# A change to a kernel

A Trainium2 kernel in raw Bass. Each change is traced through the code before it is run; then its result is given, and at the end why.

## The inputs

From the reference program:

~~~python
kernel_name = 'mk_gnn_resnorm_d4_gnn_r8_a47b42'
~~~

The reference program's inputs, by name, type and shape:

~~~text
x: float32 [6250, 96]
src: int32 [106250]
dst: int32 [106250]
edge_attr_17: float32 [106250, 17]
edge_attr_32: float32 [106250, 32]
L0_gnn_W1_msg: float32 [96, 96]
L0_gnn_W1_edge: float32 [32, 96]
L0_gnn_W1_root: float32 [96, 96]
L0_gnn_b1: float32 [96]
L0_gnn_W2_msg: float32 [96, 96]
L0_gnn_W2_edge: float32 [32, 96]
L0_gnn_W2_root: float32 [96, 96]
L0_gnn_b2: float32 [96]
L1_gnn_W1: float32 [96, 17]
L1_gnn_b1: float32 [96]
L1_gnn_W2: float32 [96, 96]
L1_gnn_b2: float32 [96]
L1_gnn_Ws: float32 [96, 96]
L1_gnn_bs: float32 [96]
L1_gnn_Wn: float32 [96, 96]
L1_gnn_bn: float32 [96]
L3_gnn_weight: float32 [96, 96]
L3_gnn_bias: float32 [96]
~~~

## The kernel

This version passes the check below. Parts that the changes do not touch are left out, as marked.

~~~python
from contextlib import ExitStack
import concourse.bass as bass
from concourse import mybir
F32 = mybir.dt.float32
BF16 = mybir.dt.bfloat16
I32 = mybir.dt.int32
ALU = mybir.AluOpType
ACT = mybir.ActivationFunctionType
AX = mybir.AxisListType
N, E, D = 6250, 106250, 96
DE32 = 32
COPIES = (0, 64, 96)
PART_AT = (0, 64, 96)
P = 128
QT = 4
Q = QT * P
CT = 4 * QT
CHUNK = CT * P
PAIRS = -(-E // (2 * CHUNK))
EP = PAIRS * 2 * CHUNK
TILES = EP // P
QUARTERS = 8 * PAIRS
GT = 5
GROUPS = 10
GPAIRS = GROUPS // 2
NT = GT * GROUPS
NP = NT * P
GN = GT * P
# ... lines 29 to 34 stand in the diff
PASSES = 6
EDGE32, EDGE17, PLAIN = "edge32", "edge17", "plain"
# ... lines 37 to 49 stand in the diff
    out_v = out.rearrange("(t p) f -> p t f", p=P)
    bn_dim = nc.vector.BN_STATS_DIM
    ctx = ExitStack()
    with ctx:
        def sb(name, shape, dt=F32):
            return ctx.enter_context(nc.sbuf_tensor(name, shape, dt))
        def sem(name):
            return ctx.enter_context(nc.semaphore(name))
        src_ix = sb("src_ix", [P, 2, CT], I32)
        gath = sb("gath", [P, 2, CT, D])
        ea = sb("ea", [P, 2, CHUNK])
# ... lines 61 to 64 left out
        msg = sb("msg", [P, 2, QT * D])
        hid = sb("hid", [D + 1, 2, Q])
        scan = sb("scan", [D, 2, CHUNK])
        back = sb("back", [P, 2, CT * D])
        hot_lo = sb("hot_lo", [P, 2, QT, P], BF16)
        hot_hi = sb("hot_hi", [P, 2, QT, NT], BF16)
        x_sb = sb("x_sb", [P, NT, D])
        r_sb = sb("r_sb", [P, NT, D])
# ... lines 73 to 83 left out
        end_ix = sb("end_ix", [P, 2, GT], I32)
        ends = sb("ends", [P, NT], I32)
        ids = sb("ids", [P, 2, TILES], I32)
        part = sb("part", [P, TILES], I32)
        lo = {k: sb(f"lo_{k}", [P, TILES], BF16) for k in ("dst", "src")}
        hi = {k: sb(f"hi_{k}", [P, TILES], BF16) for k in ("dst", "src")}
        flag = sb("flag", [P, TILES])
        keep_s = sb("keep_s", [P, TILES], BF16)
        keep_m = sb("keep_m", [P, TILES], BF16)
        deg = sb("deg", [P, NT])
        below = sb("below", [P, NT])
        tile_sum = sb("tile_sum", [P, NT])
        has = sb("has", [P, NT])
        norms = sb("norms", [P, 2, NT])
        roots = sb("roots", [P, 2, NT])
        dis, inn = norms[:, 0, :], norms[:, 1, :]
        dis2 = sb("dis2", [P, NT])
        outn = sb("outn", [P, NT])
        ident = sb("ident", [P, P])
        upper = sb("upper", [P, P])
        ones = sb("ones", [P, P])
# ... lines 105 to 110 stand in the diff
                 ("msg2", w_l0_msg2), ("root2", w_l0_root2), ("edge2", w_l0_edge2),
                 ("edge_in_b", b_edge_in), ("edge_out", w_edge_out),
                 ("self", w_self), ("neigh", w_neigh), ("l3", w_l3)]
        for name, ap in loads:
            W[name] = sb(f"w_{name}", list(ap.shape))
        banks = ctx.enter_context(nc.psum_tensor("banks", [P, 8, 512], F32))
        back_ps = [banks[:, b, 0:QT * D] for b in (0, 1)]
        w_ps = [banks[:, b, 0:QT * D] for b in (2, 3)]
        turn_ps = [banks[0:D, b, :] for b in (4, 5)]
# ... lines 120 to 128 stand in the diff
        s_seq = sem("s_seq")
        s_const = sem("s_const")
        s_split = sem("s_split")
        s_keep_made = sem("s_keep_made")
        s_keep_out = sem("s_keep_out")
        s_x = sem("s_x")
        s_ix = [sem(f"s_ix{b}") for b in (0, 1)]
        s_ea = [sem(f"s_ea{b}") for b in (0, 1)]
# ... lines 137 to 143 left out
        s_w_parts = sem("s_w_parts")
        s_w = sem("s_w")
        s_msg = sem("s_msg")
        s_turn = sem("s_turn")
        s_scan = sem("s_scan")
        s_back = sem("s_back")
# ... lines 150 to 176 stand in the diff
                pair(i, False, False)
            pair(PAIRS - 1, False, True)
        def over_groups(eng, *stages):
            def step(i, b, known):
                for stage, lag in stages:
                    g = 2 * i + b - lag if known else None
                    if not known or 0 <= g < GROUPS:
# ... lines 184 to 186 left out
            with eng.Fori(2, GPAIRS) as i:
                step(i, 0, False)
                step(i, 1, False)
            for s in range(GROUPS, GROUPS + max(lag for _, lag in stages)):
# ... lines 191 to 193 left out
        def of_group(table, i, b):
            return table[:, bass.ds((2 * i + b) * GT, GT), :]
        def spread(table, i, b):
            return table[:, bass.ds((2 * i + b) * GT, GT)].unsqueeze(2).to_broadcast([P, GT, D])
        block = ctx.enter_context(nc.Block())
        @block.sync
        def _(sp):
            for name, ap in loads:
                sp.dma_start(W[name][:, :], ap).then_inc(s_weights if name in FIRST_USED else s_more_weights, 16)
            def load_x_t(i, b, first):
                if not first:
                    sp.wait_ge(s_mm[0], 2 * i + b - 1)
                sp.dma_start(node_t[0:D, b, :], x_t[:, bass.ds((2 * i + b) * GN, GN)]).then_inc(s_nt_in[b], 16)
            def store_y(n, table):
                def group(i, b, first):
                    sp.wait_ge(s_y[n], 2 * i + b + 1)
                    sp.dma_start(of_group(table, i, b), y[:, b, :, :]).then_inc(s_table[n][b], 16)
                return group
# ... lines 212 to 217 stand in the diff
            sp.wait_ge(s_keep_out, 32)
            for p in range(PASSES):
                edge_src = {EDGE32: ea32_t, EDGE17: ea17_t}.get(KIND[p])
                keep_d = keep_max_d if IS_MAX[p] else keep_sum_d
                def loads_of_pair(i, first, last):
                    for b in (0, 1):
                        q = 8 * i + 4 * b
# ... lines 225 to 231 stand in the diff
                                if KIND[p] == EDGE17:
                                    sp.wait_ge(s_hid_ps, q - 4)
# ... lines 234 to 243 stand in the diff
                if p == 0:
                    over_groups(sp, (store_y(n, tables_v[1]), 0))
                elif p == 1:
                    def store_node(i, b, first):
                        sp.wait_ge(s_node[n], 2 * i + b + 1)
                        sp.dma_start(of_group(tables_v[2], i, b), node[:, b, :, :]).then_inc(s_table[n][b], 16)
                    over_groups(sp, (store_node, 0))
                elif p < 5:
                    def store_r(i, b, first):
                        sp.wait_ge(s_y[n], 2 * i + b + 1)
                        sp.dma_start(of_group(tables_v[p + 1], i, b), of_group(r_sb, i, b)).then_inc(s_table[n][b], 16)
                    over_groups(sp, (store_r, 0))
                else:
                    over_groups(sp, (store_y(n, out_v), 0))
            for b in (0, 1):
                sp.wait_ge(s_table[PASSES][b], 16 * GPAIRS)
        @block.gpsimd
        def _(pool):
            pool.memset(ident[:, :], 1.0)
            pool.memset(upper[:, :], 1.0)
            pool.memset(ones[:, :], 1.0)
            pool.memset(zero_row[:, :], 0.0)
            pool.iota(iota_i[:, :], [[1, P]], base=0, channel_multiplier=0).then_inc(s_const, 1)
            pool.drain()
            pool.tensor_copy(iota_b[:, :], iota_i[:, :]).then_inc(s_const, 1)
            pool.affine_select(out=ident[:, :], in_=ident[:, :], compare_op=ALU.is_equal, fill=0.0, base=0,
# ... lines 270 to 275 stand in the diff
                def gather_pair(i, first, last):
                    for b in (0, 1):
                        pool.wait_ge(s_ix[b], 16 * (PAIRS * p + i + 1))
                        for k in range(4):
                            if not first:
                                q = QUARTERS * p + 8 * i + 4 * b + k - 7
                                pool.wait_ge(s_turn if KIND[p] == PLAIN else s_msg, q)
                            pool.sem_inc(s_passed, 1)
                            for t in range(QT * k, QT * k + QT):
                                pool.indirect_dma_start(
                                    gath[:, b, t, :], None, tables[p][:, :],
                                    bass.IndirectOffsetOnAxis(ap=src_ix[:, b, t:t + 1], axis=0),
# ... lines 288 to 294 left out
                def gather_ends(i, b, first):
                    if not first:
                        pool.wait_ge({2: s_nturn, 5: s_node}.get(p, s_agg_used)[n], 2 * i + b - 1)
                    pool.tensor_copy(end_ix[:, b, :], ends[:, bass.ds((2 * i + b) * GT, GT)]).then_inc(s_end_ix[n], 1)
                    pool.wait_ge(s_end_ix[n], 2 * i + b + 1)
                    pool.sem_inc(s_passed, 1)
                    for t in range(GT):
                        pool.indirect_dma_start(
                            agg[:, b, t, :], None, rows[:, :],
                            bass.IndirectOffsetOnAxis(ap=end_ix[:, b, t:t + 1], axis=0),
                        ).then_inc(s_agg[n][b], 16)
                over_groups(pool, (gather_ends, 0))
        @block.tensor
        def _(pe):
            pe.wait_ge(s_const, 5)
            pe.wait_ge(s_weights, 16 * len(FIRST_USED))
            def products(done, b, weights):
                for to, w in zip((y_ps[b], r_ps[b]), weights):
# ... lines 313 to 315 left out
                    for t in range(GT):
                        m = pe.matmul(to[:, t * D:(t + 1) * D], node_t[0:k, b, t * P:(t + 1) * P], W[w][:, :],
                                      start=True, stop=True)
                m.then_inc(done, 1)
            def project_x(i, b, first):
                pe.wait_ge(s_nt_in[b], 16 * (i + 1))
                if not first:
                    pe.wait_ge(s_y[0], 2 * i + b - 1)
                products(s_mm[0], b, ("msg1", None))
            def root_x(i, b, first):
                pe.wait_ge(s_nt_in[b], 16 * (i + 1 + GPAIRS))
# ... lines 327 to 334 stand in the diff
                if p < 3:
                    pe.wait_ge(s_copied[p], GROUPS)
                def hidden(i, k):
                    b, at = k // 4, k % 4 * Q
                    if at == 0:
# ... lines 340 to 342 left out
                    for n in range(3):
                        m = pe.matmul(hid_ps[k % 2], w_parts[n][:, :], parts[:, b, at:at + Q],
                                      start=n == 0, stop=n == 2)
                    m.then_inc(s_hid_ps, 1)
                def edge_rows(i, k):
                    b, at = k // 4, k % 4 * Q
                    if not under(i, k, 2):
                        pe.wait_ge(s_msg, base + 8 * i + k - 1)
                    if KIND[p] == EDGE17:
                        pe.wait_ge(s_hid, 8 * i + k + 1)
                    elif at == 0:
                        pe.wait_ge(s_ea[b], 16 * (PAIRS * p + i + 1))
                    for t in range(QT):
                        if KIND[p] == EDGE17:
                            lhs, w = hid[:, k % 2, t * P:(t + 1) * P], W["edge_out"]
                        else:
                            lhs, w = ea[0:DE32, b, at + t * P:at + (t + 1) * P], W["edge1" if p == 0 else "edge2"]
                        m = pe.matmul(w_ps[k % 2][:, t * D:(t + 1) * D], lhs, w[:, :], start=True, stop=True)
                    m.then_inc(s_w, 1)
                def turn(i, k):
                    if KIND[p] == PLAIN:
                        pe.wait_ge(s_gath[k], 16 * QT * (PAIRS * p + i + 1))
# ... lines 365 to 389 left out
                def count(i, k, first, last):
# ... lines 391 to 393 left out
                    pe.wait_ge(s_hot, hist_base + 8 * i + k - 1)
# ... lines 395 to 420 left out
                if p == 0:
                    pe.wait_ge(s_deg, 1)
                    pe.matmul(pre_ps[:, 0:NT], upper[:, :], deg[:, :], start=True, stop=True)
                    pe.matmul(pre_ps[:, NT:2 * NT], ones[:, :], deg[:, :], start=True, stop=True).then_inc(s_prefix, 1)
                    pe.wait_ge(s_ends, 1)
                def turn_nodes(i, b, first):
                    if p == 2:
                        pe.wait_ge(s_agg[n][b], 16 * GT * (i + 1))
                    else:
                        pe.wait_ge(s_node[n], 2 * i + b + 1)
                    if not (first and b == 0):
                        pe.wait_ge(s_nt[n], 2 * i + b)
                    for t in range(GT):
                        m = pe.transpose(node_turn_ps[:, t * P:(t + 1) * P],
                                         agg[:, b, t, :] if p == 2 else node[:, b, t, :], ident[:, :])
                    m.then_inc(s_nturn[n], 1)
                weights = {0: ("msg2", "root2"), 1: (None, "self"), 2: ("neigh", None), 5: ("l3", None)}.get(p)
                def multiply(i, b, first):
                    pe.wait_ge(s_nt[n], 2 * i + b + 1)
                    if not first:
                        pe.wait_ge(s_copied[n], 2 * i + b - 1)
                    products(s_mm[n], b, weights)
# ... lines 443 to 445 left out
        def _(act):
            act.dma_start(part[:, :], dst_now).then_inc(s_seq, 16)
            act.dma_start(flag[:, :].bitcast(I32), dst_before).then_inc(s_seq, 16)
            act.dma_start(ids[:, 0, :], dst_t).then_inc(s_ids, 16)
            act.dma_start(ids[:, 1, :], src_t).then_inc(s_ids, 16)
            def leave_x(i, b, first):
                if not first:
                    act.wait_ge(s_table[0][b], 16 * i)
                act.wait_ge(s_mm[0], 2 * i + b + 1)
                act.activation(y[:, b, :, :], y_ps[b].rearrange("p (t f) -> p t f", f=D), ACT.Copy).then_inc(s_y[0], 1)
            def load_x_t_again(i, b, first):
                act.wait_ge(s_mm[0], GROUPS + 2 * i + b - 1)
                act.dma_start(node_t[0:D, b, :], x_t[:, bass.ds((2 * i + b) * GN, GN)]).then_inc(s_nt_in[b], 16)
            def leave_root(i, b, first):
                act.wait_ge(s_mm[0], GROUPS + 2 * i + b + 1)
                act.activation(of_group(r_sb, i, b), r_ps[b].rearrange("p (t f) -> p t f", f=D), ACT.Copy)\
                   .then_inc(s_copied[0], 1)
# ... lines 463 to 468 stand in the diff
                base = QUARTERS * p
                def hidden_relu(i, k):
                    act.wait_ge(s_hid_ps, 8 * i + k + 1)
                    if not under(i, k, 2):
                        act.wait_ge(s_w, base + 8 * i + k - 1)
                    act.activation(hid[0:D, k % 2, :], hid_ps[k % 2], ACT.Relu, bias=W["edge_in_b"][:, 0:1])\
                       .then_inc(s_hid, 1)
                def evacuate(i, k, first):
# ... lines 477 to 484 left out
                    act.activation(back[:, b, g * QT * D:(g + 1) * QT * D], back_ps[g8 % 2], ACT.Copy).then_inc(s_evac, 1)
                    if g == 3:
                        act.wait_ge(s_evac, base + 8 * i + k - LAG + 1)
                        act.dma_start(rows_v[:, bass.ds(2 * turn_i + b, 1), :].rearrange("p c x -> p (c x)"),
                                      back[:, b, :]).then_inc(s_rows[b], 16)
                def take_part(i, b, n):
                    rows_in = slice(PART_AT[n], P)
                    if n == 0:
                        act.wait_ge(s_ea[b], 16 * (2 * PAIRS + len(COPIES) * (i + 1)))
# ... lines 494 to 497 left out
                    act.activation(parts[rows_in, b, :], ea[rows_in, b, :], ACT.Copy).then_inc(s_part[n], 1)
# ... lines 499 to 522 left out
                def take_turned(i, b, first):
                    act.wait_ge(s_nturn[n], 2 * i + b + 1)
                    if not first:
                        act.wait_ge(s_mm[n], 2 * i + b - 1)
                    act.activation(node_t[0:D, b, :], node_turn_ps, ACT.Copy).then_inc(s_nt[n], 1)
                def leave(i, b, first):
                    if p == 1:
                        act.activation(of_group(x_sb, i, b), node[:, b, :, :], ACT.Copy)
                    act.wait_ge(s_mm[n], 2 * i + b + 1)
                    if p == 0:
                        if not first:
                            act.wait_ge(s_table[n][b], 16 * i)
                        act.activation(y[:, b, :, :], y_ps[b].rearrange("p (t f) -> p t f", f=D), ACT.Copy)\
                           .then_inc(s_y[n], 1)
                    act.activation(of_group(r_sb, i, b), r_ps[b].rearrange("p (t f) -> p t f", f=D), ACT.Copy)\
                       .then_inc(s_copied[n], 1)
                def deviation(i, b, first):
                    act.wait_ge(s_var[n], 2 * i + b + 1)
                    act.activation(dev[:, b, :], mean_var[:, b, :, 1], ACT.Sqrt, bias=eps[:, 0:1]).then_inc(s_dev[n], 1)
# ... lines 542 to 546 left out
                if stages:
                    over_groups(act, *stages)
        @block.vector
        def _(ve):
            ve.memset(eps[:, :], EPS)
            ve.memset(w_in[DE32:COPIES[1], :], 0.0)
# ... lines 553 to 558 stand in the diff
            ve.tensor_scalar(flag[:, :], flag[:, :], 2.0, -1.0, ALU.mult, ALU.add)
# ... lines 560 to 572 stand in the diff
                ve.tensor_copy(w_parts[n][:, :], w_in[:, :])
                ve.drain()
                if n < 2:
                    ve.tensor_tensor(w_in[:, :], w_in[:, :], w_parts[n][:, :], ALU.subtract)
            ve.memset(parts[DE32:COPIES[1], :, :], 0.0)
            ve.memset(ea[DE32:COPIES[1], :, :], 0.0).then_inc(s_w_parts, 1)
            ve.wait_ge(s_const, 5)
            ve.drain()
            for p in range(PASSES):
                base = QUARTERS * p
                keep_op, take_op = (ALU.min, ALU.max) if IS_MAX[p] else (ALU.mult, ALU.add)
                def message(i, k):
                    ve.wait_ge(s_w, base + 8 * i + k + 1)
                    ve.wait_ge(s_gath[k], 16 * QT * (PAIRS * p + i + 1))
                    if not under(i, k, 2):
                        ve.wait_ge(s_turn, base + 8 * i + k - 1)
                    ve.tensor_tensor(msg[:, k % 2, :], w_ps[k % 2],
                                     gath[:, k // 4, QT * (k % 4):QT * (k % 4) + QT, :].rearrange("p t f -> p (t f)"),
                                     ALU.add if KIND[p] == EDGE32 else ALU.mult).then_inc(s_msg, 1)
                def leave_rest(i, b, n):
                    rows_in = slice(PART_AT[n + 1], P)
                    ve.wait_ge(s_part[n], 2 * i + b + 1)
                    ve.tensor_tensor(ea[rows_in, b, :], ea[rows_in, b, :], parts[rows_in, b, :], ALU.subtract)\
                      .then_inc(s_rest[n], 1)
                def scan_quarter(i, k, first):
                    b, at = k // 4, k % 4 * Q
                    if at == 0:
# ... lines 600 to 604 left out
                    else:
                        ve.wait_ge(s_scan, base + 8 * i + k)
                        start = scan[:, b, at - 1:at] if at else scan[:, 1 - b, CHUNK - 1:CHUNK]
                    ve.wait_ge(s_turn, base + 8 * i + k + 1)
                    ve.tensor_tensor_scan(scan[:, b, at:at + Q], keep[:, b, at:at + Q], turn_ps[k % 2],
                                          start, keep_op, take_op).then_inc(s_scan, 1)
                hist_base = QUARTERS * (p // 3)
                def one_hots(i, k, first):
                    if p not in HISTOGRAM:
                        return
                    side = HISTOGRAM[p]
# ... lines 616 to 627 stand in the diff
                    leave_rest(0, 1, 0)
                if KIND[p] != PLAIN:
                    message(0, 0)
                def pair(i, first, last):
                    for k in range(8):
                        if KIND[p] != PLAIN and not (last and k == 7):
# ... lines 634 to 636 left out
                        if KIND[p] == EDGE17 and k in SPLIT_AT and not (last and k > 1):
# ... lines 638 to 640 left out
                over_pairs(ve, pair)
                if p == 0:
                    ve.wait_ge(s_hist, QUARTERS)
                    ve.tensor_copy(deg[:, :], hist_ps).then_inc(s_deg, 1)
                    ve.drain()
                    ve.tensor_scalar(norms[:, 0, :], deg[:, :], 1.0, None, ALU.add)
# ... lines 647 to 660 stand in the diff
                    ve.wait_ge(s_roots, 1)
                    ve.reciprocal(norms[:, :, :], roots[:, :, :])
                    ve.drain()
                    ve.tensor_tensor(dis2[:, :], dis, dis, ALU.mult)
                elif p == 3:
                    ve.wait_ge(s_hist, 2 * QUARTERS)
                    ve.tensor_scalar(outn[:, :], hist_ps, 1.0, None, ALU.max).then_inc(s_deg, 1)
                    ve.wait_ge(s_roots, 2)
                    ve.reciprocal(outn[:, :], roots[:, 0, :])
                    ve.drain()
# ... lines 671 to 673 left out
                if p < 3:
                    ve.wait_ge(s_copied[p], GROUPS)
                def statistics(b):
                    ve.drain()
                    for t in range(GT):
                        ve.bn_stats(moments[:, t, :], v[:, b, t, :])
                    ve.drain()
                    for t in range(GT):
                        last = ve.bn_aggr(mean_var[:, b, t, :], moments[:, t, :])
                    last.then_inc(s_var[n], 1)
                def add_and_rectify(i, b, first):
                    ve.drain()
                    ve.wait_ge(s_agg[n][b], 16 * GT * (i + 1))
                    ve.tensor_tensor(v[:, b, :, :], agg[:, b, :, :], of_group(r_sb, i, b), ALU.add)\
                      .then_inc(s_agg_used[n], 1)
                    ve.drain()
                    if p == 0:
                        if not first:
                            ve.wait_ge(s_nturn[n], 2 * i + b - 1)
                        ve.scalar_tensor_tensor(node[:, b, :, :], v[:, b, :, :], SLOPE, v[:, b, :, :],
                                                ALU.mult, ALU.max).then_inc(s_node[n], 1)
                    else:
                        ve.scalar_tensor_tensor(sq[:, :, :], v[:, b, :, :], SLOPE, v[:, b, :, :], ALU.mult, ALU.max)
                        ve.drain()
                        ve.tensor_tensor(v[:, b, :, :], sq[:, :, :], of_group(x_sb, i, b), ALU.add)
                        statistics(b)
                def dense_sum(i, b, first):
                    products_in = y_ps[b].rearrange("p (t f) -> p t f", f=D)
                    ve.drain()
                    ve.wait_ge(s_mm[n], 2 * i + b + 1)
                    if p == 2:
                        ve.tensor_tensor(v[:, b, :, :], products_in, of_group(r_sb, i, b), ALU.add)\
                          .then_inc(s_copied[n], 1)
                        ve.drain()
                        ve.scalar_tensor_tensor(v[:, b, :, :], v[:, b, :, :], 0.0, of_group(x_sb, i, b), ALU.max, ALU.add)
                    else:
                        ve.tensor_tensor(v[:, b, :, :], products_in, of_group(x_sb, i, b), ALU.add)\
                          .then_inc(s_copied[n], 1)
                    statistics(b)
                def hop(i, b, first):
                    ve.drain()
                    ve.wait_ge(s_agg[n][b], 16 * GT * (i + 1))
                    ve.tensor_tensor(v[:, b, :, :], agg[:, b, :, :], of_group(r_sb, i, b), ALU.add)\
                      .then_inc(s_agg_used[n], 1)
                    ve.drain()
                    if p == 3:
                        ve.tensor_tensor(of_group(r_sb, i, b), v[:, b, :, :], spread(dis2, i, b), ALU.mult)\
                          .then_inc(s_y[n], 1)
                    else:
                        ve.tensor_tensor(v[:, b, :, :], v[:, b, :, :], spread(dis, i, b), ALU.mult)
                        ve.drain()
                        ve.tensor_tensor(v[:, b, :, :], v[:, b, :, :], of_group(x_sb, i, b), ALU.add)
                        statistics(b)
                def scale_in(i, b, first):
                    ve.wait_ge(s_agg[n][b], 16 * GT * (i + 1))
                    if not first:
                        ve.wait_ge(s_nturn[n], 2 * i + b - 1)
                    ve.tensor_tensor(node[:, b, :, :], agg[:, b, :, :], spread(inn, i, b), ALU.mult)\
                      .then_inc(s_node[n], 1)
                def normalise(i, b, first):
                    ve.drain()
                    ve.wait_ge(s_dev[n], 2 * i + b + 1)
                    ve.reciprocal(rstd[:, :], dev[:, b, :])
                    ve.drain()
# ... lines 738 to 742 left out
                    if p == 1:
                        if not first:
                            ve.wait_ge(s_nturn[n], 2 * i + b - 1)
                            ve.wait_ge(s_copied[n], 2 * i + b - 1)
                            ve.wait_ge(s_table[n][b], 16 * i)
                        scaled(lambda t: node[:, b, t, :]).then_inc(s_node[n], 1)
                    elif p == 5:
                        if not first:
                            ve.wait_ge(s_table[n][b], 16 * i)
                        scaled(lambda t: y[:, b, t, :]).then_inc(s_y[n], 1)
                    else:
                        scaled(lambda t: x_sb[:, bass.ds((2 * i + b) * GT + t, 1), :].rearrange("p a f -> p (a f)"))
                        ve.drain()
                        ve.tensor_tensor(of_group(r_sb, i, b), of_group(x_sb, i, b),
                                         spread(dis if p == 2 else outn, i, b), ALU.mult).then_inc(s_y[n], 1)
# ... lines 758 to 763 left out
def kernel(x, src, dst, edge_attr_17, edge_attr_32, L0_gnn_W1_msg, L0_gnn_W1_edge, L0_gnn_W1_root, L0_gnn_b1,
           L0_gnn_W2_msg, L0_gnn_W2_edge, L0_gnn_W2_root, L0_gnn_b2, L1_gnn_W1, L1_gnn_b1, L1_gnn_W2, L1_gnn_b2,
           L1_gnn_Ws, L1_gnn_bs, L1_gnn_Wn, L1_gnn_bn, L3_gnn_weight, L3_gnn_bias):
    import numpy as np
    import concourse.bacc as bacc
    from concourse.bass_utils import run_bass_kernel_spmd
    def padded(a, size, fill=0):
# ... lines 771 to 783 stand in the diff
        "w_edge_out": np.vstack([np.asarray(L1_gnn_W2).T, L1_gnn_b2]),
        "w_self": np.vstack([np.asarray(L1_gnn_Ws).T, L1_gnn_bs]),
        "w_neigh": np.vstack([np.asarray(L1_gnn_Wn).T, L1_gnn_bn]),
        "w_l3": np.vstack([L3_gnn_weight, L3_gnn_bias]),
    }
    nc = bacc.Bacc("TRN2", target_bir_lowering=False, num_devices=1)
    arrays, args = {}, {}
    for name, a in inputs.items():
        a = np.ascontiguousarray(a)
        arrays[f"in_{name}"] = a
        args[name] = nc.dram_tensor(f"in_{name}", a.shape, mybir.dt.from_np(a.dtype), kind="ExternalInput").ap()
    args["out"] = nc.dram_tensor("out_x", (NP, D), F32, kind="ExternalOutput").ap()
    gnn_kernel(nc, **args)
    result = run_bass_kernel_spmd(nc, [arrays], core_ids=[0])
    return result.results[0]["out_x"][:N]
~~~

## The check

Each version is built for the chip and then run in the instruction-level simulator with its race detector on. The run must end, and the outputs must be finite and agree with the reference within bounds. A version can fail by a data race, a semaphore race, a deadlock, NaN or inf, wrong values, a read of memory that it has not written, or a refusal by the build. The simulator fills memory that was never written with NaN and refuses most reads of bytes that still belong to an earlier tile.

## Change 1, to the kernel above

~~~diff
--- before.py
+++ after.py
@@ -29,6 +29,8 @@
 GF = GT * D
 SPLIT_AT = {3: (1, 0, 0), 4: (1, 0, 1), 5: (1, 0, 2), 7: (1, 1, 0), 0: (0, 1, 1), 1: (0, 1, 2)}
 LAG = 5
+ROW = 2 * DE32 + 2
+SRC_AT, DST_AT = 2 * DE32, 2 * DE32 + 1
 BIG = 3.3895313892515355e38
 EPS = 1e-5
 SLOPE = 0.01
@@ -37,13 +39,19 @@
 KIND = [EDGE32, EDGE32, EDGE17, PLAIN, PLAIN, PLAIN]
 IS_MAX = [True, True, False, False, False, False]
 HISTOGRAM = {0: "dst", 3: "src"}
-def gnn_kernel(nc, x_nodes, x_t, src_t, dst_t, dst_now, dst_before, ea17_t, ea32_t,
+def gnn_kernel(nc, x_nodes, x_t, src_t, dst_t, dst_now, dst_before, ea17_t, ea32_t, ea17_rows, ea32_rows,
                w_l0_msg1, w_l0_root1, w_l0_edge1, w_l0_msg2, w_l0_root2, w_l0_edge2,
                w_edge_in, b_edge_in, w_edge_out, w_self, w_neigh, w_l3, out):
     tables = [nc.dram_tensor(f"table{p}", [NP, D], F32).ap() for p in range(PASSES)]
     rows = nc.dram_tensor("scanned_rows", [EP + 1, D], F32).ap()
     keep_sum_d = nc.dram_tensor("keep_sum_d", [1, EP], BF16).ap()
     keep_max_d = nc.dram_tensor("keep_max_d", [1, EP], BF16).ap()
+    ordered = nc.dram_tensor("ordered", [EP, ROW], F32).ap()
+    ordered_ea = {EDGE32: nc.dram_tensor("ordered_ea32_t", [DE32, EP], F32).ap(),
+                  EDGE17: nc.dram_tensor("ordered_ea17_t", [DE32, EP], F32).ap()}
+    ordered_src = nc.dram_tensor("ordered_src_t", [P, TILES], I32).ap()
+    ordered_dst = nc.dram_tensor("ordered_dst", [1 + EP], I32).ap()
+    dst_seq = dst_now.rearrange("p n -> (p n)").unsqueeze(0)
     rows_v = rows[0:EP, :].rearrange("(c p j) f -> p c (j f)", p=P, j=CT)
     tables_v = [t.rearrange("(t p) f -> p t f", p=P) for t in tables]
     x_v = x_nodes.rearrange("(t p) f -> p t f", p=P)
@@ -105,6 +113,22 @@
         iota_i = sb("iota_i", [P, P], I32)
         iota_b = sb("iota_b", [P, P], BF16)
         zero_row = sb("zero_row", [1, D])
+        falls = sb("falls", [P, 1])
+        unordered = sb("unordered", [P, 1], I32)
+        edge_row = sb("edge_row", [P, ROW])
+        edge_col = sb("edge_col", [2 * DE32, P])
+        dst_all = sb("dst_all", [P, P], I32)
+        dst_all_f = sb("dst_all_f", [P, P])
+        dst_f = sb("dst_f", [P, 1])
+        lower = sb("lower", [P, P])
+        one_lo = sb("one_lo", [P, P])
+        one_lo_t = sb("one_lo_t", [P, P])
+        one_hi = sb("one_hi", [P, NT])
+        place = sb("place", [P, NT])
+        rank = sb("rank", [P, 1])
+        found = sb("found", [P, 1])
+        to = sb("to", [P, 1], I32)
+        minus_one = sb("minus_one", [1, 1], I32)
         W = {}
         FIRST_USED = ("msg1", "root1")
         loads = [("msg1", w_l0_msg1), ("root1", w_l0_root1), ("edge1", w_l0_edge1),
@@ -120,9 +144,32 @@
         hid_ps = [banks[0:D, b, :] for b in (6, 7)]
         hist_ps = banks[:, 6, 0:NT]
         pre_ps = banks[:, 7, 0:2 * NT]
+        falls_ps = banks[:, 7, 0:1]
+        one_lo_ps, edge_col_ps = banks[:, 2, 0:P], banks[0:2 * DE32, 2, 0:P]
+        place_ps, count_ps = banks[:, 3, 0:NT], banks[:, 4, 0:NT]
         node_turn_ps = banks[0:D, 2:4, :].rearrange("p b c -> p (b c)")[:, 0:GN]
         y_ps = [banks[:, b, 0:GF] for b in (4, 5)]
         r_ps = [banks[:, b, 0:GF] for b in (6, 7)]
+        s_falls = sem("s_falls")
+        s_falls_sum = sem("s_falls_sum")
+        s_order = sem("s_order")
+        o_hot = sem("o_hot")
+        o_hist = sem("o_hist")
+        o_hist_all = sem("o_hist_all")
+        o_prefix = sem("o_prefix")
+        o_tile = sem("o_tile")
+        o_load = sem("o_load")
+        o_one = sem("o_one")
+        o_turn = sem("o_turn")
+        o_turned = sem("o_turned")
+        o_found = sem("o_found")
+        o_to = sem("o_to")
+        o_put = sem("o_put")
+        o_row = sem("o_row")
+        o_col_ps = sem("o_col_ps")
+        o_col = sem("o_col")
+        o_ids = sem("o_ids")
+        o_out = sem("o_out")
         s_weights = sem("s_weights")
         s_more_weights = sem("s_more_weights")
         s_ids = sem("s_ids")
@@ -150,27 +197,27 @@
         s_evac = sem("s_evac")
         s_rows = [sem(f"s_rows{b}") for b in (0, 1)]
         s_passed = sem("s_passed")
-        s_sp_passed = sem("s_sp_passed")
         s_hot = sem("s_hot")
         s_hist = sem("s_hist")
         s_deg = sem("s_deg")
         s_prefix = sem("s_prefix")
         s_ends = sem("s_ends")
         s_roots = sem("s_roots")
-        NODE = range(PASSES + 1)
+        def in_parts(name, *which):
+            return {n: sem(f"{name}_{n}") for n in which}
         s_nt_in = [sem(f"s_nt_in{b}") for b in (0, 1)]
-        s_end_ix = [sem(f"s_end_ix_{n}") for n in NODE]
-        s_agg = [[sem(f"s_agg{b}_{n}") for b in (0, 1)] for n in NODE]
-        s_agg_used = [sem(f"s_agg_used_{n}") for n in NODE]
-        s_node = [sem(f"s_node_{n}") for n in NODE]
-        s_nturn = [sem(f"s_nturn_{n}") for n in NODE]
-        s_nt = [sem(f"s_nt_{n}") for n in NODE]
-        s_mm = [sem(f"s_mm_{n}") for n in NODE]
-        s_copied = [sem(f"s_copied_{n}") for n in NODE]
-        s_y = [sem(f"s_y_{n}") for n in NODE]
-        s_var = [sem(f"s_var_{n}") for n in NODE]
-        s_dev = [sem(f"s_dev_{n}") for n in NODE]
-        s_table = [[sem(f"s_table{b}_{n}") for b in (0, 1)] for n in NODE]
+        s_end_ix = in_parts("s_end_ix", 1, 2, 3, 4, 5, 6)
+        s_agg = {n: [sem(f"s_agg{b}_{n}") for b in (0, 1)] for n in (1, 2, 3, 4, 5, 6)}
+        s_agg_used = in_parts("s_agg_used", 1, 2, 4, 5)
+        s_node = in_parts("s_node", 1, 2, 6)
+        s_nturn = in_parts("s_nturn", 1, 2, 3, 6)
+        s_nt = in_parts("s_nt", 1, 2, 3, 6)
+        s_mm = in_parts("s_mm", 0, 1, 2, 3, 6)
+        s_copied = in_parts("s_copied", 0, 1, 2, 3, 6)
+        s_y = in_parts("s_y", 0, 1, 3, 4, 5, 6)
+        s_var = in_parts("s_var", 2, 3, 5, 6)
+        s_dev = in_parts("s_dev", 2, 3, 5, 6)
+        s_table = {n: [sem(f"s_table{b}_{n}") for b in (0, 1)] for n in range(PASSES + 1)}
         def over_pairs(eng, pair):
             pair(0, True, False)
             with eng.Fori(1, PAIRS - 1) as i:
@@ -212,6 +259,42 @@
             for to in COPIES:
                 sp.dma_start(w_in[to:to + DE32, :], w_edge_in).then_inc(s_w_in, 16)
             over_groups(sp, (load_x_t, 0), (store_y(0, tables_v[0]), 1))
+            sp.wait_ge(s_order, 1)
+            out_of_order = sp.value_load(unordered[0:1, 0:1], min_val=0, max_val=1)
+            with sp.If(out_of_order > 0):
+                with sp.Fori(0, TILES) as t:
+                    sp.wait_ge(o_tile, t + 1)
+                    sp.sem_inc(s_passed, 1)
+                    tile = bass.ds(P * t, P)
+                    sp.dma_start(edge_row[:, 0:DE32], ea32_rows[tile, :]).then_inc(o_load, 16)
+                    sp.dma_start(edge_row[:, DE32:2 * DE32], ea17_rows[tile, :]).then_inc(o_load, 16)
+                    sp.dma_start(dst_all[:, :], dst_seq[0:1, tile].to_broadcast([P, P])).then_inc(o_load, 16)
+                sp.wait_ge(o_tile, TILES + 1)
+                sp.dma_start(ordered_dst[0:1].unsqueeze(0), minus_one[:, :]).then_inc(o_out, 16)
+                with sp.Fori(0, TILES) as t:
+                    sp.wait_ge(o_out, 16 + 48 * t)
+                    sp.sem_inc(s_passed, 1)
+                    sp.wait_ge(o_ids, t + 1)
+                    sp.sem_inc(s_passed, 1)
+                    tile = bass.ds(P * t, P)
+                    sp.dma_start(edge_row[:, :], ordered[tile, :]).then_inc(o_row, 16)
+                    sp.wait_ge(o_col, t + 1)
+                    sp.sem_inc(s_passed, 1)
+                    sp.dma_start(ordered_ea[EDGE32][:, tile], edge_col[0:DE32, :]).then_inc(o_out, 16)
+                    sp.dma_start(ordered_ea[EDGE17][:, tile], edge_col[DE32:2 * DE32, :]).then_inc(o_out, 16)
+                    sp.dma_start(ordered_dst[bass.ds(P * t + 1, P)].unsqueeze(1),
+                                 edge_row[:, DST_AT:DST_AT + 1].bitcast(I32)).then_inc(o_out, 16)
+                sp.wait_ge(o_ids, TILES + 1)
+                sp.dma_start(ordered_src, ids[:, 1, :]).then_inc(o_out, 16)
+                sp.wait_ge(o_out, 16 + 48 * TILES + 16)
+                sp.dma_start(part[:, :], ordered_dst[1:1 + EP].rearrange("(p n) -> p n", p=P)).then_inc(s_seq, 16)
+                sp.dma_start(flag[:, :].bitcast(I32), ordered_dst[0:EP].rearrange("(p n) -> p n", p=P)).then_inc(s_seq, 16)
+            def load_edges(to, given, ordered_here, done):
+                sp.sem_inc(s_passed, 1)
+                with sp.If(out_of_order > 0):
+                    sp.dma_start(to, ordered_here).then_inc(done, 16)
+                with sp.Else():
+                    sp.dma_start(to, given).then_inc(done, 16)
             sp.wait_ge(s_keep_made, 2)
             sp.dma_start(keep_sum_d[0, :].rearrange("(p n) -> p n", p=P), keep_s[:, :]).then_inc(s_keep_out, 16)
             sp.dma_start(keep_max_d[0, :].rearrange("(p n) -> p n", p=P), keep_m[:, :]).then_inc(s_keep_out, 16)
@@ -225,7 +308,8 @@
                         if not first:
                             for k in range(4):
                                 sp.wait_ge(s_gath[4 * b + k], 16 * QT * (PAIRS * p + i))
-                        sp.dma_start(src_ix[:, b, :], src_t[:, bass.ds(CT * (2 * i + b), CT)]).then_inc(s_ix[b], 16)
+                        tiles = bass.ds(CT * (2 * i + b), CT)
+                        load_edges(src_ix[:, b, :], src_t[:, tiles], ordered_src[:, tiles], s_ix[b])
                         at = bass.ds(CHUNK * (2 * i + b), CHUNK)
                         if edge_src is not None:
                             if not first:
@@ -234,10 +318,10 @@
                                 else:
                                     sp.wait_ge(s_w, QUARTERS * p + q - 4)
                             for to in (COPIES if KIND[p] == EDGE17 else (0,)):
-                                sp.dma_start(ea[to:to + DE32, b, :], edge_src[:, at]).then_inc(s_ea[b], 16)
+                                load_edges(ea[to:to + DE32, b, :], edge_src[:, at], ordered_ea[KIND[p]][:, at], s_ea[b])
                         if not first:
                             sp.wait_ge(s_scan, QUARTERS * p + q - 4)
-                            sp.sem_inc(s_sp_passed, 1)
+                            sp.sem_inc(s_passed, 1)
                         sp.dma_start(keep[:, b, :], keep_d[0:1, at].to_broadcast([D, CHUNK])).then_inc(s_keep[b], 16)
                 over_pairs(sp, loads_of_pair)
                 n = p + 1
@@ -270,6 +354,19 @@
                                pattern=[[-1, P]], channel_multiplier=1).then_inc(s_const, 1)
             pool.affine_select(out=upper[:, :], in_=upper[:, :], compare_op=ALU.is_ge, fill=0.0, base=0,
                                pattern=[[1, P]], channel_multiplier=-1).then_inc(s_const, 1)
+            pool.wait_ge(s_order, 1)
+            out_of_order = pool.value_load(unordered[0:1, 0:1], min_val=0, max_val=1)
+            with pool.If(out_of_order > 0):
+                pool.memset(minus_one[:, :], -1)
+                pool.drain()
+                pool.sem_inc(o_tile, 1)
+                with pool.Fori(0, TILES) as t:
+                    pool.wait_ge(o_to, t + 1)
+                    pool.sem_inc(s_passed, 1)
+                    pool.indirect_dma_start(ordered[:, :], bass.IndirectOffsetOnAxis(ap=to[:, 0:1], axis=0),
+                                            edge_row[:, :], None).then_inc(o_put, 16)
+                    pool.wait_ge(o_put, 16 * t + 16)
+                    pool.sem_inc(o_tile, 1)
             for p in range(PASSES):
                 for b in (0, 1):
                     pool.wait_ge(s_table[p][b], 16 * GPAIRS)
@@ -327,8 +424,33 @@
                 if not first:
                     pe.wait_ge(s_copied[0], 2 * i + b - 1)
                 products(s_mm[0], b, (None, "root1"))
+            pe.wait_ge(s_falls, 1)
+            pe.matmul(falls_ps, ones[:, :], falls[:, :], start=True, stop=True).then_inc(s_falls_sum, 1)
             over_groups(pe, (project_x, 0))
+            pe.wait_ge(s_order, 1)
             over_groups(pe, (root_x, 0))
+            out_of_order = pe.value_load(unordered[0:1, 0:1], min_val=0, max_val=1)
+            with pe.If(out_of_order > 0):
+                pe.wait_ge(s_y[0], GROUPS)
+                pe.wait_ge(s_copied[0], GROUPS)
+                with pe.Fori(0, QUARTERS) as q:
+                    pe.wait_ge(o_hot, q + 1)
+                    for t in range(QT):
+                        m = pe.matmul(hist_ps, hot_lo[:, 0, t, :], hot_hi[:, 0, t, :], start=t == 0, stop=t == QT - 1)
+                    m.then_inc(o_hist, 1)
+                pe.wait_ge(o_hist_all, 1)
+                pe.matmul(pre_ps[:, 0:NT], upper[:, :], place[:, :], start=True, stop=True)
+                pe.matmul(pre_ps[:, NT:2 * NT], ones[:, :], place[:, :], start=True, stop=True).then_inc(o_prefix, 1)
+                with pe.Fori(0, TILES) as t:
+                    pe.wait_ge(o_one, t + 1)
+                    pe.transpose(one_lo_ps, one_lo[:, :], ident[:, :]).then_inc(o_turn, 1)
+                    pe.matmul(count_ps, one_lo[:, :], one_hi[:, :], start=True, stop=True)
+                    pe.wait_ge(o_turned, t + 1)
+                    pe.matmul(place_ps, one_lo_t[:, :], place[:, :], start=True, stop=True).then_inc(o_found, 1)
+                with pe.Fori(0, TILES) as t:
+                    pe.wait_ge(o_row, 16 * t + 16)
+                    pe.sem_inc(s_passed, 1)
+                    pe.transpose(edge_col_ps, edge_row[:, 0:2 * DE32], ident[:, :]).then_inc(o_col_ps, 1)
             pe.wait_ge(s_more_weights, 16 * (len(loads) - len(FIRST_USED)))
             for p in range(PASSES):
                 base = QUARTERS * p
@@ -463,6 +585,15 @@
             over_groups(act, (leave_x, 0))
             over_groups(act, (load_x_t_again, 0), (leave_root, 1))
             act.dma_start(x_sb[:, :, :], x_v).then_inc(s_x, 16)
+            act.wait_ge(s_order, 1)
+            out_of_order = act.value_load(unordered[0:1, 0:1], min_val=0, max_val=1)
+            with act.If(out_of_order > 0):
+                with act.Fori(0, TILES) as t:
+                    act.wait_ge(o_turn, t + 1)
+                    act.activation(one_lo_t[:, :], one_lo_ps, ACT.Copy).then_inc(o_turned, 1)
+                with act.Fori(0, TILES) as t:
+                    act.wait_ge(o_col_ps, t + 1)
+                    act.activation(edge_col[:, :], edge_col_ps, ACT.Copy).then_inc(o_col, 1)
             act.wait_ge(s_const, 5)
             act.dma_start(rows[EP:EP + 1, :], zero_row[:, :]).then_inc(s_rows[1], 16)
             for p in range(PASSES):
@@ -553,6 +684,78 @@
             ve.memset(hid[D:D + 1, :, :], 1.0)
             ve.memset(node_t[D:D + 1, :, :], 1.0).then_inc(s_const, 1)
             ve.wait_ge(s_seq, 32)
+            ve.tensor_tensor(keep_s[:, :], part[:, :], flag[:, :].bitcast(I32), ALU.is_lt)
+            ve.drain()
+            ve.tensor_reduce(falls[:, :], keep_s[:, :], AX.X, ALU.max).then_inc(s_falls, 1)
+            ve.wait_ge(s_falls_sum, 1)
+            ve.tensor_scalar(unordered[:, :], falls_ps, 0.5, None, ALU.is_gt).then_inc(s_order, 1)
+            def split_ids(n, k):
+                tile_ids, place_ids = (back[:, b, 0:TILES].bitcast(I32) for b in (0, 1))
+                ve.tensor_scalar(tile_ids, ids[:, n, :], 7, None, ALU.arith_shift_right)
+                ve.tensor_scalar(place_ids, ids[:, n, :], P - 1, None, ALU.bitwise_and)
+                ve.drain()
+                ve.tensor_copy(hi[k][:, :], tile_ids)
+                ve.tensor_copy(lo[k][:, :], place_ids)
+                ve.drain()
+            def quarter_hots(side, h, q):
+                at = bass.ds(q * QT, QT)
+                ve.tensor_tensor(hot_lo[:, h, :, :], lo[side][:, at].unsqueeze(2).to_broadcast([P, QT, P]),
+                                 iota_b[:, :].unsqueeze(1).to_broadcast([P, QT, P]), ALU.is_equal)
+                return ve.tensor_tensor(hot_hi[:, h, :, :], hi[side][:, at].unsqueeze(2).to_broadcast([P, QT, NT]),
+                                        iota_b[:, 0:NT].unsqueeze(1).to_broadcast([P, QT, NT]), ALU.is_equal)
+            def edges_below(prefix_ps):
+                ve.tensor_copy(tile_sum[:, :], prefix_ps[:, NT:2 * NT])
+                ve.drain()
+                ve.tensor_tensor_scan(below[:, :], ones[:, 0:NT], tile_sum[:, :], 0.0, ALU.mult, ALU.add)
+                ve.drain()
+                ve.tensor_tensor(below[:, :], below[:, :], tile_sum[:, :], ALU.subtract)
+                ve.drain()
+                ve.tensor_tensor(below[:, :], below[:, :], prefix_ps[:, 0:NT], ALU.add)
+                ve.drain()
+            ve.wait_ge(s_const, 5)
+            ve.wait_ge(s_order, 1)
+            out_of_order = ve.value_load(unordered[0:1, 0:1], min_val=0, max_val=1)
+            with ve.If(out_of_order > 0):
+                ve.wait_ge(s_ids, 32)
+                split_ids(0, "dst")
+                ve.memset(place[:, :], 0.0)
+                with ve.Fori(0, QUARTERS) as q:
+                    quarter_hots("dst", 0, q).then_inc(o_hot, 1)
+                    ve.wait_ge(o_hist, q + 1)
+                    ve.tensor_tensor(place[:, :], place[:, :], hist_ps, ALU.add)
+                    ve.drain()
+                ve.tensor_scalar(lower[:, :], upper[:, :], -1.0, 1.0, ALU.mult, ALU.add).then_inc(o_hist_all, 1)
+                ve.wait_ge(o_prefix, 1)
+                edges_below(pre_ps)
+                ve.tensor_tensor(place[:, :], below[:, :], place[:, :], ALU.subtract)
+                ve.drain()
+                with ve.Fori(0, TILES) as t:
+                    ve.wait_ge(o_load, 48 * t + 48)
+                    for n, at in ((0, DST_AT), (1, SRC_AT)):
+                        ve.tensor_copy(edge_row[:, at:at + 1].bitcast(I32), ids[:, n, bass.ds(t, 1)])
+                    ve.tensor_scalar(one_lo[:, :], iota_b[:, :], lo["dst"][:, bass.ds(t, 1)], None, ALU.is_equal)
+                    ve.tensor_scalar(one_hi[:, :], iota_b[:, 0:NT], hi["dst"][:, bass.ds(t, 1)], None, ALU.is_equal)\
+                      .then_inc(o_one, 1)
+                    ve.tensor_copy(dst_all_f[:, :], dst_all[:, :])
+                    ve.tensor_copy(dst_f[:, :], ids[:, 0, bass.ds(t, 1)])
+                    ve.drain()
+                    ve.scalar_tensor_tensor(dst_all_f[:, :], dst_all_f[:, :], dst_f[:, 0:1], lower[:, :],
+                                            ALU.is_equal, ALU.mult)
+                    ve.drain()
+                    ve.tensor_reduce(rank[:, :], dst_all_f[:, :], AX.X, ALU.add)
+                    ve.wait_ge(o_found, t + 1)
+                    ve.tensor_tensor(below[:, :], place_ps, one_hi[:, :], ALU.mult)
+                    ve.tensor_tensor(place[:, :], place[:, :], count_ps, ALU.add)
+                    ve.drain()
+                    ve.tensor_reduce(found[:, :], below[:, :], AX.X, ALU.add)
+                    ve.drain()
+                    ve.tensor_tensor(to[:, :], found[:, :], rank[:, :], ALU.add).then_inc(o_to, 1)
+                ve.sem_inc(o_ids, 1)
+                with ve.Fori(0, TILES) as t:
+                    ve.wait_ge(o_row, 16 * t + 16)
+                    ve.tensor_copy(ids[:, 0, bass.ds(t, 1)], edge_row[:, DST_AT:DST_AT + 1].bitcast(I32))
+                    ve.tensor_copy(ids[:, 1, bass.ds(t, 1)], edge_row[:, SRC_AT:SRC_AT + 1].bitcast(I32)).then_inc(o_ids, 1)
+                ve.wait_ge(s_seq, 64)
             ve.tensor_tensor(flag[:, :], part[:, :], flag[:, :].bitcast(I32), ALU.is_equal)
             ve.drain()
             ve.tensor_copy(keep_s[:, :], flag[:, :]).then_inc(s_keep_made, 1)
@@ -560,13 +763,9 @@
             ve.drain()
             ve.tensor_scalar(keep_m[:, :], flag[:, :], BIG, None, ALU.mult).then_inc(s_keep_made, 1)
             ve.wait_ge(s_ids, 32)
-            for n, k in enumerate(("dst", "src")):
-                ve.drain()
-                ve.tensor_scalar(part[:, :], ids[:, n, :], 7, None, ALU.arith_shift_right)
-                ve.tensor_scalar(ids[:, n, :], ids[:, n, :], P - 1, None, ALU.bitwise_and)
-                ve.drain()
-                ve.tensor_copy(hi[k][:, :], part[:, :])
-                ve.tensor_copy(lo[k][:, :], ids[:, n, :])
+            ve.drain()
+            split_ids(0, "dst")
+            split_ids(1, "src")
             ve.wait_ge(s_w_in, 16 * len(COPIES))
             for n in range(3):
                 ve.drain()
@@ -616,12 +815,7 @@
                     h = k % 2
                     if not (first and k < 2):
                         ve.wait_ge(s_hist, hist_base + 8 * i + k - 1)
-                    at = bass.ds((8 * i + k) * QT, QT)
-                    ve.tensor_tensor(hot_lo[:, h, :, :], lo[side][:, at].unsqueeze(2).to_broadcast([P, QT, P]),
-                                     iota_b[:, :].unsqueeze(1).to_broadcast([P, QT, P]), ALU.is_equal)
-                    ve.tensor_tensor(hot_hi[:, h, :, :], hi[side][:, at].unsqueeze(2).to_broadcast([P, QT, NT]),
-                                     iota_b[:, 0:NT].unsqueeze(1).to_broadcast([P, QT, NT]), ALU.is_equal)\
-                      .then_inc(s_hot, 1)
+                    quarter_hots(side, h, 8 * i + k).then_inc(s_hot, 1)
                 if KIND[p] == EDGE17:
                     leave_rest(0, 0, 0)
                     leave_rest(0, 0, 1)
@@ -647,14 +841,7 @@
                     ve.tensor_scalar(norms[:, 1, :], deg[:, :], 1.0, None, ALU.max).then_inc(s_deg, 1)
                     ve.tensor_scalar(has[:, :], deg[:, :], 0.5, None, ALU.is_gt)
                     ve.wait_ge(s_prefix, 1)
-                    ve.tensor_copy(tile_sum[:, :], pre_ps[:, NT:2 * NT])
-                    ve.drain()
-                    ve.tensor_tensor_scan(below[:, :], ones[:, 0:NT], tile_sum[:, :], 0.0, ALU.mult, ALU.add)
-                    ve.drain()
-                    ve.tensor_tensor(below[:, :], below[:, :], tile_sum[:, :], ALU.subtract)
-                    ve.drain()
-                    ve.tensor_tensor(below[:, :], below[:, :], pre_ps[:, 0:NT], ALU.add)
-                    ve.drain()
+                    edges_below(pre_ps)
                     ve.scalar_tensor_tensor(below[:, :], below[:, :], -1.0 - EP, has[:, :], ALU.add, ALU.mult)
                     ve.drain()
                     ve.tensor_scalar(ends[:, :], below[:, :], float(EP), None, ALU.add).then_inc(s_ends, 1)
@@ -771,13 +958,14 @@
         a = np.asarray(a)
         return np.concatenate([a, np.full((size - a.shape[0],) + a.shape[1:], fill, a.dtype)])
     src, dst = padded(src, EP, NP - 1), padded(dst, EP, NP - 1)
+    ea17, ea32 = padded(edge_attr_17, EP), padded(edge_attr_32, EP)
     x = padded(x, NP)
     before = np.concatenate([np.full((1,), -1, dst.dtype), dst[:-1]])
     inputs = {
         "x_nodes": x, "x_t": x.T,
         "src_t": src.reshape(TILES, P).T, "dst_t": dst.reshape(TILES, P).T,
         "dst_now": dst.reshape(P, TILES), "dst_before": before.reshape(P, TILES),
-        "ea17_t": padded(padded(edge_attr_17, EP).T, DE32), "ea32_t": padded(edge_attr_32, EP).T,
+        "ea17_t": padded(ea17.T, DE32), "ea32_t": ea32.T, "ea17_rows": padded(ea17.T, DE32).T, "ea32_rows": ea32,
         "w_l0_msg1": L0_gnn_W1_msg, "w_l0_root1": np.vstack([L0_gnn_W1_root, L0_gnn_b1]), "w_l0_edge1": L0_gnn_W1_edge,
         "w_l0_msg2": L0_gnn_W2_msg, "w_l0_root2": np.vstack([L0_gnn_W2_root, L0_gnn_b2]), "w_l0_edge2": L0_gnn_W2_edge,
         "w_edge_in": padded(np.asarray(L1_gnn_W1).T, DE32), "b_edge_in": np.asarray(L1_gnn_b1)[:, None],
~~~

### Trace

1. Hunks in order.
   - Constants: `ROW`=66, `SRC_AT`=64, `DST_AT`=65.
   - DRAM: `ordered*` scratch, two `*_rows` inputs, and view `dst_seq`.
   - SBUF: about sixteen small tiles.
   - PSUM views: `falls_ps` (bank 7), `one_lo_ps`/`edge_col_ps` (2), `place_ps` (3), `count_ps` (4).
   - Semaphores: twenty-three new names less regrouping, `s_sp_passed` merged into `s_passed`, per-node lists turned into dicts.
   - SP: sorting branch and `load_edges`. Pool: scatter branch. PE: falls matmul and branch. ACT: branch.
   - Vector: order test, `split_ids`, `quarter_hots`, `edges_below`, and branch.
   - Host: new arrays.

2. Sizes: `PAIRS`=26, `EP`=106496, `TILES`=832, `QUARTERS`=208. New SBUF per partition is about 3.8 KB: five 512-byte 128-wide tiles plus `edge_col` 512, `edge_row` 264, `one_hi` and `place` 200 each, and scraps. The visible large tiles, with plausible sizes for the unseen ones, leave tens of KiB below 208 KiB, so growth is small.

3. Semaphore count. The old lists took 10×7 plus 2×14 = 98. The new ones take 6+12+4+3+4+4+5+5+6+4+4+14 = 71. The correct count of new names is 20 (three `s_*`, seventeen `o_*`), not 23, and one is dropped. The total falls by 8.

4. Does any use index a missing dict key? With n=p+1:
   - `gather_ends` picks `s_nturn[3]`, `s_node[6]`, otherwise `s_agg_used` at 1, 2, 4, 5. All exist.
   - `turn_nodes`/`multiply` run for n=1, 2, 3, 6, covered by `s_nturn`, `s_nt`, `s_mm`, `s_copied`.
   - `s_node` is used at 1, 2, 6.
   - Statistics run at p=1, 2, 4, 5, giving n=2, 3, 5, 6 for `s_var` and `s_dev`.
   - `s_y` is used at 0, 1, 3, 4, 5, 6; p=1 uses `s_node` instead.
   - `s_copied[p]` for p<3 needs 0, 1, 2. `s_table` keeps 0..6.
   Every printed use resolves. The stage selections at lines 542-546 and 758-763 are left out.

5. Order test. ACT issues `part` and `flag` first, and Vector waits `s_seq` 32. `keep_s` is written, drained, reduced to `falls`, and `s_falls` rises. PE waits `s_const` 5 (four Pool incs plus the Vector memset, which precedes the new code) and the weights. Could PE and Vector wait on each other? Vector needs only ACT's DMAs before `falls`, and PE needs only `s_falls`. No cycle. `ones` is written before a Pool drain and later `s_const` incs, so the read is ordered.

6. Bank 7: the falls matmul writes column 0 and Vector reads it. Next on PE is `project_x`, which writes only `y_ps` (banks 4, 5) because its second weight is None. `root_x` writes banks 6 and 7, and `pe.wait_ge(s_order, 1)` stands before it, with `s_order` attached to Vector's read. The Trainium skill makes simultaneous access to one bank and quadrant an error; this wait closes it.

7. Every `value_load` of `unordered` follows a wait on `s_order`: SP, Pool, ACT, Vector directly, PE before `root_x`. The value is 0 or 1. With dst sorted (the first predecessor is -1, padding is NP-1=6399 at the end), all `is_lt` are 0 and the branches are skipped. The kernel before, keyed on adjacent equality and counts, needs sorted edges, so its passing indicates the skipped path.

8. Skipped path, `load_edges`. First trip: i=0, b=0, Else loads `src_t[:, 0:16]` and increments `s_ix[0]` by 16. Middle i=12 reaches 16·13 in pass 0, last i=25 gives 416. Pool waits 16·(26p+i+1), so exactly one inc per call matches. EDGE17 still makes three increments on `s_ea`. The slice `at` is reused for `keep` after the conditional; an offset register computed only in one arm would be stale, but nothing printed shows the builder lowering it so.

9. `s_passed` now takes incs from SP and Pool. No printed line waits on it, so no wait can be met by the wrong inc. Removing `s_sp_passed` loses no wait.

10. `split_ids` uses `back` as int32 scratch, 832 of 1536 columns, fresh. The drain after the copies ends its use. ACT's first `evacuate` write needs PE's back product, which needs `s_scan` from a later Vector op. `hi` (<50) and `lo` (<128) are exact in bf16. `ids` stays intact, `part` is no longer clobbered, and nothing printed reads the old masked `ids`.

11. `quarter_hots(side, h, 8*i+k)` yields the same slice `(8i+k)·4`, and the inc is on the second op as before. `edges_below(pre_ps)` repeats the removed lines. The Vector wait on `s_const` merely comes earlier; Pool's five-count part depends on no wait, so no stall.

12. Taken branch, for builds and for an unsorted draw. `upper[p,j]` is 1 for j≥p, so `lower` is j<p: `rank` counts earlier equal dsts. `place` = inclusive prefix minus count, exclusive. Tile 0: `o_tile` 1, three loads to 48, `o_one` 1, transpose, `o_turned` 1, `o_found` 1, `o_to` 1, `o_put` 16, `o_tile` 2. Tile 415: loads reach 19968. Last: `o_load` 39936, `o_tile` 833.
   Is `edge_row` reloaded under the scatter? SP waits `o_tile` t+1, incremented after `o_put` 16t.

13. Second loop: t=0 waits `o_out` 16 and `o_ids` 1 (given by `sem_inc`), loads the row, then three stores to 64, which equals 16+48·1. Last value before src is 39952, then 39968 awaited. `edge_col` is rewritten by ACT only after the next row load, behind that wait. `s_seq` then reaches 64. Banks 4, 6, 7 are free by PE's waits on `s_y[0]` and `s_copied[0]`; nothing before the branch uses banks 2 and 3.

14. Operand legality: bf16 `[P,1]` scalars `lo`/`hi` are legal, since the Trainium skill says in "VectorE: DVE Perf Modes" that such a scalar is read at its own dtype. All PSUM outputs here are fp32. Pool touches no PSUM. Indirect scatter is on Pool.

15. Nothing found breaks ordering, counts or values. The riskiest new access is `falls_ps` in bank 7 beside `root_x`, closed by PE's `wait_ge(s_order, 1)`. Residual doubt is builder acceptance of the engine-level If/Else inside Fori. Forecast: it should pass.

Verdict before the run: it passes the check (chance of passing: 77 in 100).

### Result

The version passed the check.

## Why change 1 passed

A near version failed with a data race:

~~~text
PsumBankConflict: PSUM bank conflict (core 0): PE WRITE(banks) and the earlier DVE READ(banks) both use PSUM bank 7, partitions 0-31, and nothing orders them: the earlier instruction is DVE instruction #7 and engine PE is only synchronized with DVE instructions through #6.
Prior Instruction I-9168 : DVE TensorScalarPtr wait:S[s_falls_sum]>=1 out=[dt.int32@unordered_set:[[1, 128], [1, 1]]] in=[dt.float32@banks_set+3584:[[4096, 128], [1, 1]], 0.5] op0=AluOpType.is_gt reverse0=False op1=AluOpType.bypass reverse1=False apply_transpose=False is_tensor_scalar_addr=False is_scalar_tensor_tensor=False is_tensor_tensor_scan=False negate_second_output=False  update:S[s_order]++1
[cut]
~~~

From that version to this one:

~~~diff
--- before.py
+++ after.py
@@ -428,6 +428,6 @@
             pe.matmul(falls_ps, ones[:, :], falls[:, :], start=True, stop=True).then_inc(s_falls_sum, 1)
             over_groups(pe, (project_x, 0))
+            pe.wait_ge(s_order, 1)
             over_groups(pe, (root_x, 0))
-            pe.wait_ge(s_order, 1)
             out_of_order = pe.value_load(unordered[0:1, 0:1], min_val=0, max_val=1)
             with pe.If(out_of_order > 0):
~~~

The riskiest place is PSUM bank 7. `falls_ps = banks[:, 7, 0:1]` shares it with `r_ps[1]`. PE writes `falls_ps`, and Vector reads it in `ve.tensor_scalar(unordered[:, :], falls_ps, 0.5, None, ALU.is_gt).then_inc(s_order, 1)`. Soon afterwards PE runs `over_groups(pe, (root_x, 0))`, whose `products` call with `(None, "root1")` writes `r_ps[b]`, so b=1 lands in bank 7.

In this version `pe.wait_ge(s_order, 1)` stands before that call. The increment is attached to Vector's read, so the write follows it. The earlier `project_x` uses `("msg1", None)` and likely touches only banks 4 and 5; the lines that skip `None` are left out.

The near version has the wait after `root_x`. Its message names a PE write and DVE instruction #7 on bank 7, partitions 0-31. It prints the DVE read: wait on `s_falls_sum`, input offset 3584 = 7·512, update of `s_order`. PE was synchronized with DVE only through #6. The PE instruction is cut from the message, but the versions differ only in the side of the wait on which `root_x` stands, and its b=1 matmuls are the ones that write bank 7.

The rule comes from the message and from the Trainium skill's page "PSUM — Partial Sum Buffer": two engines must not touch one bank and quadrant at once. That page says the chip raises an error instead of stalling. The chip is not run.

The trace in hindsight. The forecast was right. Step 6 decided it and named the very wait that the near version misplaces; its claim about `project_x` rested on the left-out `None` test.

Step 9 is false: "`s_passed` now takes incs from SP and Pool". PE increments it too, with `pe.sem_inc(s_passed, 1)` in its third `Fori`.

Step 11 is false in "Pool's five-count part": Pool gives four of the five `s_const` increments, Vector the fifth, as step 5 has it. Step 3 already corrects step 1's 23 names to 20.

Step 2's space total and step 10's `evacuate` order rested on left-out lines. The pass settles builder acceptance of the If/Else inside `Fori`. Whether the sorting branch ever executed is not shown, so its values stay open.

To carry over. When a change puts a small result into a PSUM bank that another view already uses, check that the next matmul into that bank is ordered after the read of the small result, for example by a wait on a semaphore attached to that read or to a later compute instruction of the engine that reads, and that the wait stands before the matmul.
